# A change to a kernel

A Trainium2 kernel in Tile for eight cores. Each change is traced through the code before it is run; then its result is given, and at the end why.

## The inputs

From the reference program:

~~~python
kernel_name = 'mk_metaformer_d1_conv_nchw384_r4_bbacc4'
~~~

The reference program's inputs, by name, type and shape, before any split over the cores:

~~~text
x: bfloat16 [4, 96, 56, 56]
L0_conv_xl: bfloat16 [1]
L0_conv_qkv_w: bfloat16 [288, 96]
L0_conv_proj_w: bfloat16 [96, 96]
L0_conv_proj_b: bfloat16 [96]
L0_ffn_gate_w: bfloat16 [96, 4]
L0_ffn_gate_b: bfloat16 [4]
L0_ffn_w1: bfloat16 [4, 96, 384]
L0_ffn_b1: bfloat16 [4, 384]
L0_ffn_w2: bfloat16 [4, 384, 96]
L0_ffn_b2: bfloat16 [4, 96]
~~~

## The kernel

This version passes the check below.

~~~python
import numpy as np
import ml_dtypes
import concourse.bass as bass
import concourse.tile as tile
from concourse import mybir
from concourse.libnrt import PhysicalAddress, ArmIdentity
from concourse.replica_groups import get_dma_mask_from_physical
F32 = mybir.dt.float32
BF16 = mybir.dt.bfloat16
ALU = mybir.AluOpType
ACT = mybir.ActivationFunctionType
AX = mybir.AxisListType
C = 96
NT = 14
P = 112
NW = 49
WARM = (6, 4, 17, 1, 9, 8, 3, 3, 3, 2, 4, 3, 1, 2)
def input_shard_spec():
    return {"x": (("core_a", "core_b"), None, "hbm", None)}
def _consts():
    cols = {}
    parts = []
    off = 0
    def add(name, a):
        nonlocal off
        full = np.zeros((128, a.shape[1]), np.float32)
        full[: a.shape[0]] = a
        cols[name] = (off, off + a.shape[1], a.shape[0])
        off += a.shape[1]
        parts.append(full)
    add("c96", 96.0 * np.eye(96) - 1.0)
    add("ident", np.eye(128))
    add("ones", np.ones((128, 1)))
    p = np.arange(P)
    j = (p % 56) // 8
    k = np.arange(27) % 9
    ok = (k[None, :] >= j[:, None]) & (k[None, :] <= j[:, None] + 2)
    add("p7", (j[:, None] == np.arange(7)[None, :]) / 64.0)
    cols["early"] = (0, off, 128)
    hd = np.arange(96) // 12
    add("hm", (hd[:, None] == np.arange(8)[None, :]).astype(np.float32))
    add("dg", (np.arange(52)[:, None] // 4 == np.arange(13)[None, :]).astype(np.float32))
    add("mask", np.tile(np.where(ok, 0.0, -1e30), (1, 14)))
    g = np.zeros((6, 9))
    g[1:6, 1:8] = 1
    add("ing", g.reshape(1, 54))
    return np.concatenate(parts, 1).astype(ml_dtypes.bfloat16), cols
def kernel(tc, ins, outs):
    nc = tc.nc
    out = outs[0]
    arr, cols = _consts()
    NCC = arr.shape[1]
    ctab = nc.inline_tensor(arr, name="consttab")
    x_d = ins["x"][0].rearrange("c h w -> c (h w)")
    by_logical = {ArmIdentity(q, n=128).logical: ArmIdentity(q, n=128).pa for q in range(128)}
    with tc.sbuf_pool(name="sb", bufs=1) as sb, tc.psum_pool(name="ps", bufs=1) as ps, (
        tc.manual_schedule(
            engines={
                mybir.EngineType.PE, mybir.EngineType.Activation, mybir.EngineType.DVE
            }
        )
    ):
        nc.scalar.preload_act_table_set("natural_log_exp_and_others")
        def bank(b, name, shape, dt=F32):
            return ps.tile(shape, dt, name=name, offset=2048 * b)
        wz = sb.tile([128, 512], BF16, name="wz")
        nc.vector.memset(wz[:], 0.0)
        def warm(n, cols=512, b=7):
            w = bank(b, "warm", [128, 512])
            for _ in range(n):
                nc.tensor.matmul(
                    w[:, 0:cols], wz[:, 0:128], wz[:, 0:cols], start=True, stop=True
                )
        warm(7)
        XN = sb.tile([C, 1568], BF16, name="XN")
        cst = sb.tile([128, NCC], BF16, name="cst")
        ne = cols["early"][1]
        nc.sync.dma_start(out=XN[:, 0:784], in_=x_d[:, 0:784])
        nc.scalar.dma_start(out=XN[:, 784:], in_=x_d[:, 784:])
        nc.sync.dma_start(out=cst[:, :ne], in_=ctab[:, 0:ne])
        nc.scalar.dma_start(out=cst[:, ne:], in_=ctab[:, ne:])
        def cc(name, rows=None):
            a, b, r = cols[name]
            return cst[: (rows or r), a:b]
        qkvw = sb.tile([C, 3, C], BF16, name="qkvw")
        qv = ins["L0_conv_qkv_w"].rearrange("(h s d) c -> s h d c", s=3, d=12)
        pw = sb.tile([C, C], BF16, name="pw")
        gwt = sb.tile([C, 4], BF16, name="gwt")
        pbt = sb.tile([C, 1], BF16, name="pbt")
        gbt = sb.tile([128, 4], BF16, name="gbt")
        nc.sync.dma_start(out=gwt[:], in_=ins["L0_ffn_gate_w"][:, :])
        for s in range(3):
            nc.sync.dma_start(out=qkvw[:, s, :], in_=qv[s])
        nc.sync.dma_start(out=pw[:], in_=ins["L0_conv_proj_w"][:, :])
        nc.sync.dma_start(out=pbt[:], in_=ins["L0_conv_proj_b"].rearrange("(c o) -> c o", o=1))
        nc.sync.dma_start(
            out=gbt[:],
            in_=ins["L0_ffn_gate_b"].rearrange("(o e) -> o e", o=1).broadcast_to([128, 4]),
        )
        W1 = sb.tile([C + 1, 4, 384], BF16, name="W1")
        nc.sync.dma_start(out=W1[0:C], in_=ins["L0_ffn_w1"].rearrange("e d h -> d e h"))
        nc.sync.dma_start(
            out=W1[C : C + 1], in_=ins["L0_ffn_b1"].rearrange("(o e) h -> o e h", o=1)
        )
        W2 = sb.tile([128, 4, 3, C], BF16, name="W2")
        for e in range(4):
            nc.sync.dma_start(
                out=W2[:, e], in_=ins["L0_ffn_w2"][e].rearrange("(k p) d -> p k d", p=128)
            )
        B2 = sb.tile([65, C], BF16, name="B2")
        nc.gpsimd.memset(B2[:], 0.0)
        nc.sync.dma_start(
            out=B2[:52], in_=ins["L0_ffn_b2"][:, :].unsqueeze(0).broadcast_to([13, 4, C])
        )
        pid_sp = nc.sync.partition_id()
        pid_dve = nc.vector.partition_id()
        half = pid_dve % 2
        other = (pid_dve + 1) % 2
        def const(name, v):
            t = sb.tile([128, 1], F32, name=name)
            nc.vector.memset(t[:], v)
            return t
        eps1 = const("eps1", 1e-6)
        eps2 = const("eps2", 1e-5)
        sfp = sb.tile([C, 6, 9], BF16, name="sfp")
        nc.vector.memset(sfp[:], 0.0)
        XO = sb.tile([C, 1664], BF16, name="XO")
        AT = sb.tile([65, 1664], BF16, name="AT")
        sq2 = sb.tile([C, 1664], BF16, name="sq2")
        TT = sb.tile([C + 1, 1568], BF16, name="TT")
        for t in (XO, sq2):
            nc.gpsimd.memset(t[:, 1568:], 0.0)
        xcs = sb.tile([P, NT, 128], BF16, name="xcs")
        sq1 = sb.tile([C, 1600], BF16, name="sq1")
        Sown = sb.tile([C, 7, 2, 7], F32, name="Sown")
        nc.gpsimd.memset(Sown[:], 0.0)
        Srec = sb.tile([C, 7, 2, 7], F32, name="Srec")
        nc.gpsimd.memset(Srec[:, 0:2], 0.0)
        igt = sb.tile([C, 105], BF16, name="igt")
        nc.gpsimd.memset(igt[:, 104:105], 1.0)
        qm = sb.tile([C, 9, 36], BF16, name="qm")
        nc.gpsimd.memset(qm[:], 0.0)
        aT = sb.tile([NW, 8, 6, 9], BF16, name="aT")
        nc.gpsimd.memset(aT[:], 0.0)
        Ad = sb.tile([P, 4 * 225], BF16, name="Ad")
        nc.gpsimd.memset(Ad[:], 0.0)
        po = sb.tile([65, 105], BF16, name="po")
        poc = sb.tile([65, C], BF16, name="poc")
        MT = sb.tile([65, 128], BF16, name="MT")
        for t in (po, poc, MT):
            nc.gpsimd.memset(t[:], 0.0)
        nc.gpsimd.memset(AT[:], 0.0)
        nc.gpsimd.memset(xcs[:, :, 97:128], 0.0)
        nc.gpsimd.memset(sq1[:, 1568:], 0.0)
        nc.gpsimd.tensor_copy(igt[:, 0:96], cc("ident")[:C, :C])
        nc.gpsimd.memset(TT[C : C + 1, :], 1.0)
        Wvm = sb.tile([C, 8, C], BF16, name="Wvm")
        nc.gpsimd.tensor_tensor(
            Wvm[:],
            qkvw[:, 2, :].unsqueeze(1).broadcast_to([C, 8, C]),
            cc("hm").unsqueeze(2).broadcast_to([C, 8, C]),
            ALU.mult,
        )
        def swap(recv, pairs):
            with tc.collective(
                replica_groups=[list(range(8))], shared_outs=[recv], sems=1,
                alternate_barrier_sems=True,
            ) as col:
                (sem,) = col.sems
                for arm in tc.SwitchCoreId([mybir.EngineType.Pool], n=128):
                    rank = arm.logical % 8
                    peer = by_logical[arm.logical - rank + (rank ^ 1)]
                    for to, of in pairs:
                        col.remote_dma(
                            to, of, remote_sem=sem, pid=peer.pnc, routing_id=peer.rid,
                            dma_engine_mask=get_dma_mask_from_physical(
                                arm.pa.phys, peer.phys
                            ),
                        )
                    n = bin(get_dma_mask_from_physical(peer.phys, arm.pa.phys)).count("1")
                    col.wait_inc(sem, n * len(pairs), acquire=[recv])
        GR = ((0, 448), (448, 896), (896, 1344), (1344, 1568))
        offs = (
            (0, 448, half * 1120), (448, 448, half * 224 + 448),
            (896, 448, other * 672 + 224), (1344, 56, other * 1176 + 168),
            (1400, 168, other * 1400),
        )
        for a, n, off in offs:
            nc.vector.tensor_copy(XO[:, a : a + n], XN[:, bass.ds(off, n)])
        rs = sb.tile([P, NT], F32, name="rs")
        lnv = sb.tile([P, NT], F32, name="lnv")
        prs = sb.tile([P, NT, 7], BF16, name="prs")
        pss = bank(5, "pss", [128, NT])
        psf = bank(6, "psf", [128, 28])
        def tiles(q):
            return range(4 * q, min(4 * q + 4, NT))
        def ssum(q):
            for i in tiles(q):
                nc.tensor.matmul(
                    pss[:, i : i + 1], sq1[:, i * P : i * P + 128], cc("ones")[:C, :],
                    start=True, stop=True,
                )
        for q, (a, b) in enumerate(GR):
            n = (b - a) // P
            pxc = bank(q % 3, "pxc", [C, 512])[:, 0 : b - a]
            pxt = bank(3 + q % 2, "pxt", [128, 512])[:, 0 : 96 * n].rearrange(
                "p (t c) -> p t c", c=96
            )
            nc.tensor.matmul(pxc, cc("c96", C), XO[:, a:b], start=True, stop=True)
            for t, i in enumerate(tiles(q)):
                nc.tensor.matmul(
                    pxt[:, t, :], XO[:, i * P : i * P + 128], cc("c96", C),
                    start=True, stop=True,
                )
            nc.scalar.activation(sq1[:, a:b], pxc, ACT.Square, scale=1.0 / 96.0)
            nc.vector.tensor_scalar(
                xcs[:, 4 * q : 4 * q + n, 0:96], pxt[:P], 1.0 / 96.0, None, ALU.mult
            )
            if q > 1:
                ssum(q - 2)
        ssum(2)
        pgc = bank(1, "pgc", [C, 4])
        nc.tensor.matmul(pgc[:], cc("c96", C), gwt[:], start=True, stop=True)
        psw = bank(2, "psw", [C, 2, C])
        for s in range(2):
            nc.tensor.matmul(
                psw[:, s, :], qkvw[:, s, :], cc("ident")[:C, :C], start=True, stop=True
            )
        ssum(3)
        nc.scalar.activation(lnv[:], pss[:P], ACT.Ln, bias=eps1[:P], scale=1.0 / 96.0)
        nc.scalar.activation(rs[:], lnv[:], ACT.Exp, scale=-0.5)
        nc.scalar.activation(xcs[:, :, 96:97], lnv[:].unsqueeze(2), ACT.Exp, scale=0.5)
        nc.scalar.copy(igt[:, 96:100], pgc[:])
        wT = sb.tile([C, 2, C], BF16, name="wT")
        nc.scalar.copy(wT[:], psw[:])
        warm(WARM[0], 256)
        nc.vector.tensor_tensor(
            prs[:],
            cc("p7", P).unsqueeze(1).broadcast_to([P, NT, 7]),
            rs[:].unsqueeze(2).broadcast_to([P, NT, 7]),
            ALU.mult,
        )
        for q in (3, 2, 1, 0):
            for i in tiles(q):
                nc.tensor.matmul(
                    psf[:, 7 * q : 7 * q + 7], xcs[:, i, :], prs[:, i, :],
                    start=(i == 12), stop=True, skip_group_check=True,
                )
        sfs = sb.tile([C, 2, 7], F32, name="sfs")
        sfr = sb.tile([C, 2, 7], F32, name="sfr")
        nc.vector.tensor_copy(sfs[:], psf[:C, 14:28].rearrange("c (a b) -> c a b", b=7))
        swap(sfr[:], [(sfr[:], sfs[:])])
        nc.vector.tensor_copy(
            sfp[:, 1:4, 1:8], psf[:C, 0:21].rearrange("c (a b) -> c a b", b=7)
        )
        nc.vector.tensor_tensor(igt[:, 100:104], pgc[:], igt[:, 96:100], ALU.subtract)
        rss = sb.tile([P, NT], F32, name="rss")
        nc.vector.tensor_scalar(rss[:], rs[:], float(C) ** -0.5, None, ALU.mult)
        WV = sb.tile([C, 8, 105], BF16, name="WV")
        warm(WARM[1], 256)
        NE = 105
        psp = bank(0, "psp", [C, NE])
        nc.tensor.matmul(psp[:], pw[:], igt[:], start=True, stop=True)
        psb = bank(1, "psb", [1, NE])
        nc.tensor.matmul(psb[:], pbt[:], igt[:], start=True, stop=True)
        pT = sb.tile([C, NE], BF16, name="pT")
        nc.scalar.copy(pT[:], psp[:])
        pbe = sb.tile([1, NE], BF16, name="pbe")
        nc.scalar.copy(pbe[:], psb[:])
        nc.vector.tensor_tensor(sfp[:, 4, 1:8], sfs[:, 1, :], sfr[:, 1, :], ALU.add)
        nc.vector.tensor_copy(sfp[:, 5, 1:8], sfr[:, 0, :])
        warm(WARM[9], 256)
        E = sb.tile([P, NT, 27], F32, name="E")
        sm = sb.tile([P, NT], F32, name="sm")
        rsum = sb.tile([P, NT], F32, name="rsum")
        Ars = sb.tile([P, NT, 27], BF16, name="Ars")
        w = sb.tile([P, NT], F32, name="w")
        mx = sb.tile([P, NT], F32, name="mx")
        HG = ((0, 7), (7, 14))
        pls = []
        for g, (t0, t1) in enumerate(HG):
            n = t1 - t0
            pl = bank(3 + g, "pl", [128, 512])[:, 0 : 27 * n]
            nc.tensor.matmul(
                pl, cc("ident")[:P, :], cc("mask", P)[:, 0 : 27 * n],
                start=True, stop=True, skip_group_check=True,
            )
            pl3 = pl.rearrange("p (t k) -> p t k", k=27)
            for i in range(t0, t1):
                q = i // 4
                nc.tensor.matmul(
                    pl3[:, i - t0, :],
                    XO[:, i * P : i * P + 128],
                    sfp[:, q : q + 3, :].rearrange("c a b -> c (a b)"),
                    start=False, stop=True, skip_group_check=True,
                )
            pls.append(pl3[:P])
        pwvs = []
        for g in range(2):
            pwv = bank((2, 0)[g], "pwv", [C, 4, NE])
            for h in range(4):
                nc.tensor.matmul(
                    pwv[:, h, :], Wvm[:, 4 * g + h, :], pT[:], start=True, stop=True
                )
            pwvs.append(pwv)
        warm(WARM[2], 256)
        d = sb.tile([P, NT, 27], F32, name="d")
        def b27(a):
            return a.unsqueeze(2).broadcast_to([P, 7, 27])
        g0, g1 = (slice(a, b) for a, b in HG)
        for gs, pl3 in zip((g0, g1), pls):
            nc.vector.tensor_reduce(mx[:, gs], pl3, AX.X, ALU.max)
        for gs, pl3 in zip((g0, g1), pls):
            nc.vector.tensor_tensor(d[:, gs, :], pl3, b27(mx[:, gs]), ALU.subtract)
        for gs in (g0, g1):
            nc.vector.tensor_tensor(d[:, gs, :], d[:, gs, :], b27(rss[:, gs]), ALU.mult)
            nc.scalar.activation(E[:, gs, :], d[:, gs, :], ACT.Exp)
        nc.vector.tensor_reduce(sm[:, g0], E[:, g0, :], AX.X, ALU.add)
        nc.vector.reciprocal(rsum[:, g0], sm[:, g0])
        nc.vector.tensor_reduce(sm[:, g1], E[:, g1, :], AX.X, ALU.add)
        nc.vector.tensor_tensor(w[:, g0], rsum[:, g0], rs[:, g0], ALU.mult)
        nc.vector.reciprocal(rsum[:, g1], sm[:, g1])
        nc.vector.tensor_tensor(Ars[:, g0, :], E[:, g0, :], b27(w[:, g0]), ALU.mult)
        nc.vector.tensor_tensor(w[:, g1], rsum[:, g1], rs[:, g1], ALU.mult)
        nc.vector.tensor_tensor(Ars[:, g1, :], E[:, g1, :], b27(w[:, g1]), ALU.mult)
        pSA = bank(5, "pSA", [128, 2, 64])
        for g, (t0, t1) in enumerate(HG):
            for v in range(2):
                for i in range(t0, t1):
                    q = i // 4
                    lhs = xcs[:, i, :] if v == 0 else xcs[:, i, 96:97].broadcast_to([P, 128])
                    nc.tensor.matmul(
                        pSA[:, v, 9 * q : 9 * q + 27], lhs, Ars[:, i, :],
                        start=(i == 0 and v == 0), stop=True, skip_group_check=True,
                    )
        for g in range(2):
            nc.scalar.copy(WV[:, 4 * g : 4 * g + 4, :], pwvs[g][:])
        band = Ad[:].rearrange("p (q y) -> p q y", y=225)[:, :, 0:216].rearrange(
            "p q (t k) -> p q t k", k=54
        )[:, :, :, 0:27]
        nc.vector.tensor_tensor(
            band[:, 0:3],
            E[:, 0:12, :].rearrange("p (q t) k -> p q t k", t=4),
            rsum[:, 0:12].rearrange("p (q t) -> p q t", t=4)
            .unsqueeze(3).broadcast_to([P, 3, 4, 27]),
            ALU.mult,
        )
        nc.vector.tensor_tensor(
            band[:, 3, 0:2],
            E[:, 12:14, :],
            rsum[:, 12:14].unsqueeze(2).broadcast_to([P, 2, 27]),
            ALU.mult,
        )
        inner = (
            pSA[:C, :, 0:54].rearrange("c v (a b) -> c a v b", b=9)[:, 1:6, :, 1:8]
        )
        Ssend = sb.tile([C, 5, 2, 7], F32, name="Ssend")
        nc.vector.tensor_copy(Ssend[:, ::-1], inner)
        swap(Srec[:, 2:7], [(Srec[:, 2:7], Ssend[:])])
        nc.scalar.copy(Sown[:, 0:5, 0, :], inner[:, :, 0, :])
        nc.scalar.activation(Sown[:, 0:5, 1, :], inner[:, :, 1, :], ACT.Copy, bias=1e-12)
        B2blk = sb.tile([65, 13, C], BF16, name="B2blk")
        nc.gpsimd.tensor_tensor(
            B2blk[:],
            B2[:].unsqueeze(1).broadcast_to([65, 13, C]),
            cc("dg", 65).unsqueeze(2).broadcast_to([65, 13, C]),
            ALU.mult,
        )
        for g in range(2):
            ptr = bank((6, 0)[g], "ptr", [54, 784], BF16)
            for t in range(7):
                i = 7 * g + t
                nc.tensor.transpose(
                    ptr[:, t * P : t * P + P], Ad[:, 54 * i : 54 * i + 54], cc("ident")[:P, :P]
                )
            nc.scalar.copy(AT[:54, 784 * g : 784 * g + 784], ptr[:])
        warm(WARM[4], 256)
        St = sb.tile([C, 7, 2, 7], F32, name="St")
        nc.vector.tensor_tensor(St[:], Sown[:], Srec[:], ALU.add)
        ra = sb.tile([C, 7, 7], F32, name="ra")
        nc.vector.reciprocal(ra[:], St[:, :, 1, :])
        sft = sb.tile([C, 7, 7], BF16, name="sft")
        nc.vector.tensor_tensor(sft[:], St[:, :, 0, :], ra[:], ALU.mult)
        sfl = sft[:].rearrange("c a b -> c (a b)")
        pq = bank(1, "pq", [C, 35])
        pk = bank(2, "pk", [C, NW])
        nc.tensor.matmul(pq[:], wT[:, 0, :], sfl[:, 0:35], start=True, stop=True)
        nc.tensor.matmul(pk[:], wT[:, 1, :], sfl, start=True, stop=True)
        nc.vector.scalar_tensor_tensor(
            qm[:, 0:8, 0:35],
            pq[:].unsqueeze(1).broadcast_to([C, 8, 35]),
            12.0 ** -0.5,
            cc("hm").unsqueeze(2).broadcast_to([C, 8, 35]),
            ALU.mult, ALU.mult,
        )
        kb = sb.tile([C, NW], BF16, name="kb")
        nc.scalar.copy(kb[:], pk[:])
        VP8 = sb.tile([NW, 8, NE], BF16, name="VP8")
        for g in range(2):
            pvp = bank((3, 4)[g], "pvp", [NW, 4, NE])
            nc.tensor.matmul(
                pvp[:].rearrange("n h o -> n (h o)"), sfl,
                WV[:, 4 * g : 4 * g + 4, :].rearrange("c h o -> c (h o)"),
                start=True, stop=True,
            )
            nc.scalar.copy(VP8[:, 4 * g : 4 * g + 4, :], pvp[:])
        G = 108
        plg = bank(5, "plg", [G, 3, NW])
        for i in range(3):
            nc.tensor.matmul(
                plg[:, i, :], qm[:, 3 * i : 3 * i + 3, :].rearrange("c a b -> c (a b)"), kb[:],
                start=True, stop=True,
            )
        NTK = 13
        LCH = ((0, 512), (512, 1024), (1024, 1536), (1536, 1568))
        CH = ((0, 512), (512, 1024), (1024, 1400), (1400, 1568))
        TL = [(128 * t, 128) for t in range(10)] + [(1280, 120), (1400, 128), (1528, 40)]
        CT = ((0, 4), (4, 8), (8, 11), (11, 13))
        L = [bank((1, 2, 0)[k], f"L{k}", [C, 512]) for k in range(3)]
        sx = bank(6, "sx", [128, 512])
        pg = sx[:, 0:104].rearrange("p (t g) -> p t g", g=8)
        pxd = sx[:C, 128:160]
        pxs = [L[0][:], L[1][:], L[2][:], pxd]
        for k in range(3):
            a, b = LCH[k]
            nc.tensor.matmul(pxs[k], cc("c96", C), XO[:, a:b], start=True, stop=False)
        for t, (a, n) in enumerate(TL):
            nc.tensor.matmul(
                pg[:, t, :], XO[:, a : a + 128], igt[:, 96:104],
                start=(t == 0), stop=True, skip_group_check=True,
            )
        nc.tensor.matmul(
            pxd, cc("c96", C), XO[:, 1536:1568], start=False, stop=True, skip_group_check=True
        )
        warm(WARM[5], 256)
        amx = sb.tile([G, 3], F32, name="amx")
        nc.vector.tensor_reduce(amx[:], plg[:], AX.X, ALU.max, negate=True)
        ae = sb.tile([G, 3, NW], F32, name="ae")
        asm = sb.tile([G, 3], F32, name="asm")
        for i in range(3):
            nc.scalar.activation(
                ae[:, i, :], plg[:, i, :], ACT.Exp, bias=amx[:, i : i + 1],
                accum_out=asm[:, i : i + 1],
            )
        nc.vector.reciprocal(asm[:], asm[:])
        at = sb.tile([G, 3, NW], BF16, name="at")
        nc.vector.tensor_tensor(
            at[:], ae[:], asm[:].unsqueeze(2).broadcast_to([G, 3, NW]), ALU.mult
        )
        patA = bank(3, "patA", [NW, 2, G], BF16)
        patB = bank(4, "patB", [NW, G], BF16)
        for i in range(2):
            nc.tensor.transpose(patA[:, i, :], at[:, i, :], cc("ident")[:G, :G])
        nc.tensor.transpose(patB[:], at[:, 2, :], cc("ident")[:G, :G])
        def heads(a, n):
            return a.rearrange("n (h m) -> n h m", m=36)[:, 0:n, 0:35].rearrange(
                "n h (a b) -> n h a b", b=7
            )
        nc.vector.tensor_copy(
            aT[:, 0:6, 1:6, 1:8], heads(patA[:].rearrange("n g m -> n (g m)"), 6)
        )
        nc.scalar.copy(aT[:, 6:8, 1:6, 1:8], heads(patB[:], 2))
        ppo = bank(5, "ppo", [54, NE])
        nc.tensor.matmul(ppo[:], cc("ing"), pbe[:], start=True, stop=False)
        warm(WARM[6], 256)
        for h in (6, 7, 0, 1, 2, 3, 4, 5):
            nc.tensor.matmul(
                ppo[:], aT[:, h].rearrange("n a b -> n (a b)"), VP8[:, h, :],
                start=False, stop=(h == 5),
            )
        warm(WARM[7], 256)
        nc.vector.tensor_scalar(
            poc[:54], ppo[:, 0:96], 96.0, ppo[:, 104:105], ALU.mult, ALU.subtract
        )
        nc.scalar.copy(po[:54], ppo[:])
        H = [sb.tile([128, 3, 512], BF16, name=f"h{j}") for j in range(3)]
        bigs = {}
        def hidden(i, k, e):
            a, b = CH[k]
            bigs[i] = big = bank(3 * (i % 2), "big", [128, 3, 512])
            for j in range(3):
                nc.tensor.matmul(
                    big[:, j, 0 : b - a], W1[:, e, j * 128 : (j + 1) * 128], TT[:, a:b],
                    start=True, stop=True,
                )
        def first_half(i, k, e):
            n = CH[k][1] - CH[k][0]
            if i not in bigs:
                hidden(i, k, e)
            h = H[i % 3]
            nc.scalar.activation(h[:, :, 0:n], bigs[i][:, :, 0:n], ACT.Gelu)
            return h
        for k in (0, 1, 2):
            a, b = LCH[k]
            nc.tensor.matmul(pxs[k], poc[:], AT[:, a:b], start=False, stop=True)
        nc.tensor.matmul(
            pxd, poc[:], AT[:, 1536:1568], start=False, stop=True, skip_group_check=True
        )
        for t, (a, n) in enumerate(TL):
            nc.tensor.matmul(
                pg[:, t, :], AT[:, a : a + 128], po[:, 96:104],
                start=False, stop=True, skip_group_check=True,
            )
        x2c = sb.tile([C, 1568], BF16, name="x2c")
        def center(k):
            a, b = LCH[k]
            nc.vector.tensor_scalar(x2c[:, a:b], pxs[k], 1.0 / 96.0, None, ALU.mult)
        ln2 = sb.tile([128, NTK], F32, name="ln2")
        rsb = sb.tile([128, NTK], BF16, name="rsb")
        rsn = sb.tile([128, NTK], F32, name="rsn")
        px5 = bank(5, "px5", [128, 512])
        pssa = bank(7, "pssa", [128, 4])
        pssb = px5[:, 0:9]
        def square(k):
            a, b = LCH[k]
            nc.scalar.activation(sq2[:, a:b], pxs[k], ACT.Square, scale=1.0 / 96.0)
        def var(t0, t1, dst):
            for t in range(t0, t1):
                a = TL[t][0]
                nc.tensor.matmul(
                    dst[:, t - t0 : t - t0 + 1], sq2[:, a : a + 128], cc("ones")[:C, :],
                    start=True, stop=True,
                )
        def rstd(t0, t1, src):
            nc.scalar.activation(
                ln2[:, t0:t1], src, ACT.Ln, bias=eps2[:], scale=1.0 / 96.0
            )
            nc.scalar.activation(rsb[:, t0:t1], ln2[:, t0:t1], ACT.Exp, scale=-0.5)
        def spread(k):
            la, lb = LCH[k]
            for t, (a, n) in enumerate(TL):
                lo, hi = max(a, la), min(a + n, lb)
                if lo < hi:
                    nc.tensor.matmul(
                        prb[k][:, lo - la : hi - la],
                        rsb[:, t : t + 1].broadcast_to([128, C]),
                        cc("ident")[:, lo - a : hi - a], start=True, stop=True,
                    )
        def t4(name):
            return sb.tile([128, NTK, 4], F32, name=name)
        def b14(a):
            return a.unsqueeze(2).broadcast_to([128, NTK, 4])
        def norm(k):
            a, b = LCH[k]
            nc.vector.tensor_tensor(TT[0:C, a:b], prb[k][:, : b - a], x2c[:, a:b], ALU.mult)
        square(0)
        center(1)
        var(0, 4, pssa)
        square(2)
        nc.vector.tensor_tensor(sq2[:, 512:1024], x2c[:, 512:1024], x2c[:, 512:1024], ALU.mult)
        nc.scalar.activation(
            ln2[:, 0:4], pssa[:], ACT.Ln, bias=eps2[:], scale=1.0 / 96.0
        )
        square(3)
        nc.scalar.activation(rsb[:, 0:4], ln2[:, 0:4], ACT.Exp, scale=-0.5)
        nc.scalar.activation(x2c[:, 1024:1536], pxs[2], ACT.Copy, scale=1.0 / 96.0)
        warm(WARM[10], 256, 3)
        var(4, 13, pssb)
        center(0)
        center(3)
        prb = [bank((3, 4, 7)[k], f"prb{k}", [C, 512]) for k in range(3)]
        prb.append(px5[:C, 64:96])
        spread(0)
        rstd(4, 13, pssb)
        nc.scalar.activation(rsn[:], ln2[:], ACT.Exp, scale=-0.5)
        nc.scalar.preload_act_table_set("gelu_and_others")
        g0 = t4("g0")
        nc.vector.tensor_copy(g0[:], pg[:, :, 0:4])
        g1 = t4("g1")
        nc.vector.tensor_tensor(g1[:], pg[:, :, 4:8], g0[:], ALU.add)
        norm(0)
        warm(WARM[8], 256, 4)
        spread(1)
        spread(3)
        warm(WARM[12], 256, 6)
        hidden(0, 0, 0)
        spread(2)
        warm(WARM[13], 256, 6)
        nc.vector.scalar_tensor_tensor(
            g1[:], g1[:], 1.0 / 96.0, b14(rsn[:]), ALU.mult, ALU.mult
        )
        norm(3)
        nc.vector.tensor_tensor(
            g1[:], g1[:], gbt[:].unsqueeze(1).broadcast_to([128, NTK, 4]), ALU.add
        )
        gm = sb.tile([128, NTK], F32, name="gm")
        nc.vector.tensor_reduce(gm[:], g1[:], AX.X, ALU.max)
        nc.vector.tensor_tensor(g1[:], g1[:], b14(gm[:]), ALU.subtract)
        th = t4("th")
        nc.scalar.activation(th[:], g1[:], ACT.Tanh, scale=0.5)
        g2 = t4("g2")
        gm2 = sb.tile([128, NTK], F32, name="gm2")
        nc.vector.tensor_scalar(g2[:], g1[:], 0.0, -1e30, ALU.is_ge, ALU.mult)
        norm(1)
        nc.vector.tensor_tensor(g2[:], g2[:], g1[:], ALU.add)
        rd = t4("rd")
        nc.vector.tensor_scalar(rd[:], th[:], -1.0, 1.0, ALU.mult, ALU.add)
        nc.vector.tensor_reduce(gm2[:], g2[:], AX.X, ALU.max)
        nc.vector.reciprocal(rd[:], rd[:])
        g3 = t4("g3")
        nc.vector.tensor_tensor(g3[:], g1[:], b14(gm2[:]), ALU.is_ge)
        ge = t4("ge")
        nc.vector.scalar_tensor_tensor(ge[:], th[:], 1.0, rd[:], ALU.add, ALU.mult)
        gz = sb.tile([128, NTK], F32, name="gz")
        nc.vector.tensor_reduce(gz[:], ge[:], AX.X, ALU.add)
        nc.vector.tensor_tensor(g2[:], g3[:], ge[:], ALU.mult)
        gs2 = sb.tile([128, NTK], F32, name="gs2")
        nc.vector.tensor_reduce(gs2[:], g2[:], AX.X, ALU.add)
        nc.vector.scalar_tensor_tensor(gs2[:], gz[:], 1e-9, gs2[:], ALU.mult, ALU.add)
        nc.vector.reciprocal(gs2[:], gs2[:])
        norm(2)
        M = t4("M")
        nc.vector.tensor_tensor(M[:], g2[:], b14(gs2[:]), ALU.mult)
        Mb = sb.tile([128, NTK, 4], BF16, name="Mb")
        nc.vector.tensor_copy(Mb[:], M[:])
        GA = ((0, 448), (448, 896), (896, 1400), (1400, 1568))
        land = [sb.tile([C, 8, b - a], BF16, name=f"land{g}") for g, (a, b) in enumerate(GA)]
        small = [1]
        def sbank(name, shape, dt=F32):
            small[0] ^= 1
            return bank(6 + small[0], name, shape, dt)
        def gate_bias():
            pmt = bank(7, "pmt", [52, 128], BF16)
            nc.tensor.transpose(pmt[:], Mb[:].rearrange("p t e -> p (t e)"), cc("ident"))
            nc.vector.tensor_copy(MT[:52], pmt[:])
        acc = {}
        def second_half(k, e, h):
            if e == 0:
                acc[k] = (
                    sb.tile([128, 4, C], F32, name="acc", tag="acc", bufs=2),
                    sb.tile([128, 4, C], BF16, name="accb", tag="accb", bufs=2),
                )
            ac, acb = acc[k]
            py = sbank("py", [128, 4, C])
            t0, t1 = CT[k]
            for t in range(t0, t1):
                a, m = TL[t]
                c0 = a - CH[k][0]
                for j in range(3):
                    nc.tensor.matmul(
                        py[:, t - t0, :], h[:, j, c0 : c0 + 128], W2[:, e, j, :],
                        start=(j == 0), stop=(j == 2),
                    )
            for t in range(t0, t1):
                m = TL[t][1]
                u = t - t0
                gcol = M[:m, t, e : e + 1]
                if e == 0:
                    nc.vector.tensor_scalar(ac[:m, u, :], py[:m, u, :], gcol, None, ALU.mult)
                else:
                    dst = acb if e == 3 else ac
                    nc.vector.scalar_tensor_tensor(
                        dst[:m, u, :], py[:m, u, :], gcol, ac[:m, u, :], ALU.mult, ALU.add
                    )
        def finish(k):
            a, b = CH[k]
            acb = acc[k][1]
            pf = sbank("pf", [C, 512])
            t0, t1 = CT[k]
            nc.tensor.matmul(
                pf[:, : b - a], po[:, 0:96], AT[:, a:b], start=True, stop=True,
                skip_group_check=True,
            )
            for t in range(t0, t1):
                m = TL[t][1]
                c0 = TL[t][0] - a
                nc.tensor.matmul(
                    pf[:, c0 : c0 + m], B2blk[:, t, :], MT[:, :m],
                    start=False, stop=True, skip_group_check=True,
                )
            for t in range(t0, t1):
                m = TL[t][1]
                c0 = TL[t][0] - a
                nc.tensor.matmul(
                    pf[:, c0 : c0 + m], acb[:m, t - t0, :], cc("ident")[:m, :m],
                    start=False, stop=True, skip_group_check=True,
                )
            for g, (ga, gb) in enumerate(GA):
                lo, hi = max(a, ga), min(b, gb)
                if lo < hi:
                    nc.vector.tensor_tensor(
                        land[g][:, 0, lo - ga : hi - ga], pf[:, lo - a : hi - a],
                        XO[:, lo:hi], ALU.add,
                    )
        steps = [(k, e) for k in range(4) for e in range(4)]
        hs = {}
        for i in range(len(steps) + 2):
            if i < len(steps):
                hs[i] = first_half(i, *steps[i])
            if i >= 3 and steps[i - 3][1] == 3:
                finish(steps[i - 3][0])
            if i >= 2:
                second_half(*steps[i - 2], hs[i - 2])
            if i == 4:
                gate_bias()
        finish(3)
        others = [t[:, 1:8] for t in land]
        with tc.collective(
            replica_groups=[list(range(8))], shared_outs=others, sems=4
        ) as col:
            sems = col.sems
            for arm in tc.SwitchCoreId([mybir.EngineType.Pool], n=128):
                rank = arm.logical % 8
                base = arm.logical - rank
                dst = by_logical[base]
                if rank == 0:
                    col.wait_entry_barrier(synchronizes=others)
                for g, (a, b) in enumerate(GA):
                    if rank == 0:
                        tot = sum(
                            bin(get_dma_mask_from_physical(
                                by_logical[base + q].phys, dst.phys)).count("1")
                            * (2 if g == 2 and q % 2 else 1)
                            for q in range(1, 8)
                        )
                        col.wait_inc(sems[g], tot, acquire=[others[g]])
                        continue
                    mask = get_dma_mask_from_physical(arm.pa.phys, dst.phys)
                    parts = ((448, 504, 0), (0, 448, 56)) if g == 2 and rank % 2 else (
                        (0, b - a, 0),
                    )
                    for lo, hi, at_ in parts:
                        col.remote_dma(
                            land[g][:, rank, at_ : at_ + hi - lo], land[g][:, 0, lo:hi],
                            remote_sem=sems[g], pid=dst.pnc, routing_id=dst.rid,
                            dma_engine_mask=mask,
                        )
            o = out.rearrange("i c h w -> c i (h w)")
            for g, (a, b) in enumerate(GA[:3]):
                lv = land[g][:].rearrange("c (i h) t -> c i h t", h=2)
                for hh in range(2):
                    d = a if hh == 0 else 3136 - b
                    nc.sync.dma_start(
                        out=o[:, :, d : d + b - a], in_=lv[:, :, hh, :], cond=(pid_sp == 0)
                    )
            nc.sync.dma_start(
                out=o[:, :, 1400:1736],
                in_=land[3][:].rearrange("c (i h) t -> c i (h t)", h=2),
                cond=(pid_sp == 0),
            )
~~~

## The check

Each version is built for the chip and then run in the instruction-level simulator with its race detector on. The run must end, and the outputs must be finite and agree with the reference within bounds. A version can fail by a data race, a semaphore race, a deadlock, NaN or inf, wrong values, a read of memory that it has not written, or a refusal by the build. The simulator fills memory that was never written with NaN and refuses most reads of bytes that still belong to an earlier tile. Tile gives a tile its slot at its first write; tiles of one tag take their slots in the order in which the code first writes them, while other ready work may be reordered; a deadlock over slots is found when the kernel is built.

## Change 1, to the kernel above

~~~diff
--- before.py
+++ after.py
@@ -39,7 +39,6 @@
     cols["early"] = (0, off, 128)
     hd = np.arange(96) // 12
     add("hm", (hd[:, None] == np.arange(8)[None, :]).astype(np.float32))
-    add("dg", (np.arange(52)[:, None] // 4 == np.arange(13)[None, :]).astype(np.float32))
     add("mask", np.tile(np.where(ok, 0.0, -1e30), (1, 14)))
     g = np.zeros((6, 9))
     g[1:6, 1:8] = 1
@@ -107,10 +106,9 @@
             nc.sync.dma_start(
                 out=W2[:, e], in_=ins["L0_ffn_w2"][e].rearrange("(k p) d -> p k d", p=128)
             )
-        B2 = sb.tile([65, C], BF16, name="B2")
-        nc.gpsimd.memset(B2[:], 0.0)
+        B2 = sb.tile([128, 4, C], BF16, name="B2")
         nc.sync.dma_start(
-            out=B2[:52], in_=ins["L0_ffn_b2"][:, :].unsqueeze(0).broadcast_to([13, 4, C])
+            out=B2[:], in_=ins["L0_ffn_b2"][:, :].unsqueeze(0).broadcast_to([128, 4, C])
         )
         pid_sp = nc.sync.partition_id()
         pid_dve = nc.vector.partition_id()
@@ -146,8 +144,7 @@
         nc.gpsimd.memset(Ad[:], 0.0)
         po = sb.tile([65, 105], BF16, name="po")
         poc = sb.tile([65, C], BF16, name="poc")
-        MT = sb.tile([65, 128], BF16, name="MT")
-        for t in (po, poc, MT):
+        for t in (po, poc):
             nc.gpsimd.memset(t[:], 0.0)
         nc.gpsimd.memset(AT[:], 0.0)
         nc.gpsimd.memset(xcs[:, :, 97:128], 0.0)
@@ -359,13 +356,6 @@
         swap(Srec[:, 2:7], [(Srec[:, 2:7], Ssend[:])])
         nc.scalar.copy(Sown[:, 0:5, 0, :], inner[:, :, 0, :])
         nc.scalar.activation(Sown[:, 0:5, 1, :], inner[:, :, 1, :], ACT.Copy, bias=1e-12)
-        B2blk = sb.tile([65, 13, C], BF16, name="B2blk")
-        nc.gpsimd.tensor_tensor(
-            B2blk[:],
-            B2[:].unsqueeze(1).broadcast_to([65, 13, C]),
-            cc("dg", 65).unsqueeze(2).broadcast_to([65, 13, C]),
-            ALU.mult,
-        )
         for g in range(2):
             ptr = bank((6, 0)[g], "ptr", [54, 784], BF16)
             for t in range(7):
@@ -418,7 +408,7 @@
         CT = ((0, 4), (4, 8), (8, 11), (11, 13))
         L = [bank((1, 2, 0)[k], f"L{k}", [C, 512]) for k in range(3)]
         sx = bank(6, "sx", [128, 512])
-        pg = sx[:, 0:104].rearrange("p (t g) -> p t g", g=8)
+        pg = sx[:, 0:117].rearrange("p (t g) -> p t g", g=9)
         pxd = sx[:C, 128:160]
         pxs = [L[0][:], L[1][:], L[2][:], pxd]
         for k in range(3):
@@ -426,7 +416,7 @@
             nc.tensor.matmul(pxs[k], cc("c96", C), XO[:, a:b], start=True, stop=False)
         for t, (a, n) in enumerate(TL):
             nc.tensor.matmul(
-                pg[:, t, :], XO[:, a : a + 128], igt[:, 96:104],
+                pg[:, t, :], XO[:, a : a + 128], igt[:, 96:105],
                 start=(t == 0), stop=True, skip_group_check=True,
             )
         nc.tensor.matmul(
@@ -498,7 +488,7 @@
         )
         for t, (a, n) in enumerate(TL):
             nc.tensor.matmul(
-                pg[:, t, :], AT[:, a : a + 128], po[:, 96:104],
+                pg[:, t, :], AT[:, a : a + 128], po[:, 96:105],
                 start=False, stop=True, skip_group_check=True,
             )
         x2c = sb.tile([C, 1568], BF16, name="x2c")
@@ -566,6 +556,8 @@
         nc.scalar.preload_act_table_set("gelu_and_others")
         g0 = t4("g0")
         nc.vector.tensor_copy(g0[:], pg[:, :, 0:4])
+        mean = sb.tile([128, NTK], F32, name="mean")
+        nc.vector.tensor_scalar(mean[:], pg[:, :, 8], 1.0 / 96.0, None, ALU.mult)
         g1 = t4("g1")
         nc.vector.tensor_tensor(g1[:], pg[:, :, 4:8], g0[:], ALU.add)
         norm(0)
@@ -611,18 +603,33 @@
         norm(2)
         M = t4("M")
         nc.vector.tensor_tensor(M[:], g2[:], b14(gs2[:]), ALU.mult)
-        Mb = sb.tile([128, NTK, 4], BF16, name="Mb")
-        nc.vector.tensor_copy(Mb[:], M[:])
-        GA = ((0, 448), (448, 896), (896, 1400), (1400, 1568))
-        land = [sb.tile([C, 8, b - a], BF16, name=f"land{g}") for g, (a, b) in enumerate(GA)]
+        base = sb.tile([128, NTK, C], F32, name="base")
+        baseb = sb.tile([128, 4, C], BF16, name="baseb")
+        for t, (_, m) in enumerate(TL):
+            bt = base[:m, t]
+            nc.gpsimd.tensor_scalar(
+                bt, B2[:m, 0], M[:m, t, 0:1], mean[:m, t : t + 1], ALU.mult, ALU.add
+            )
+            for e in range(1, 4):
+                to = baseb[:m, t] if e == 3 and t < 4 else bt
+                nc.gpsimd.scalar_tensor_tensor(
+                    to, B2[:m, e], M[:m, t, e : e + 1], bt, ALU.mult, ALU.add
+                )
+        L0 = [sb.tile([C, 4, b - a], BF16, name=f"land{g}") for g, (a, b) in enumerate(CH[:3])]
+        L1 = [sb.tile([C, 4, n], BF16, name=f"back{g}") for g, n in enumerate((448, 448, 504))]
+        LM = sb.tile([C, 4, 336], BF16, name="middle")
+        def staged(k):
+            return L0[k][:, 0, :] if k < 3 else LM[:, 0, 0:168]
+        pieces = (
+            ((0, 448, 0, 0), (448, 512, 1, 0)),
+            ((0, 384, 1, 64), (384, 512, 2, 56)),
+            ((0, 320, 2, 184), (320, 376, 2, 0)),
+            ((0, 168, 3, 168),),
+        )
         small = [1]
         def sbank(name, shape, dt=F32):
             small[0] ^= 1
             return bank(6 + small[0], name, shape, dt)
-        def gate_bias():
-            pmt = bank(7, "pmt", [52, 128], BF16)
-            nc.tensor.transpose(pmt[:], Mb[:].rearrange("p t e -> p (t e)"), cc("ident"))
-            nc.vector.tensor_copy(MT[:52], pmt[:])
         acc = {}
         def second_half(k, e, h):
             if e == 0:
@@ -645,43 +652,29 @@
                 m = TL[t][1]
                 u = t - t0
                 gcol = M[:m, t, e : e + 1]
-                if e == 0:
+                if e == 0 and k == 0:
                     nc.vector.tensor_scalar(ac[:m, u, :], py[:m, u, :], gcol, None, ALU.mult)
                 else:
                     dst = acb if e == 3 else ac
+                    prev = base[:m, t, :] if e == 0 else ac[:m, u, :]
                     nc.vector.scalar_tensor_tensor(
-                        dst[:m, u, :], py[:m, u, :], gcol, ac[:m, u, :], ALU.mult, ALU.add
+                        dst[:m, u, :], py[:m, u, :], gcol, prev, ALU.mult, ALU.add
                     )
         def finish(k):
             a, b = CH[k]
             acb = acc[k][1]
             pf = sbank("pf", [C, 512])
             t0, t1 = CT[k]
-            nc.tensor.matmul(
-                pf[:, : b - a], po[:, 0:96], AT[:, a:b], start=True, stop=True,
-                skip_group_check=True,
-            )
-            for t in range(t0, t1):
-                m = TL[t][1]
-                c0 = TL[t][0] - a
-                nc.tensor.matmul(
-                    pf[:, c0 : c0 + m], B2blk[:, t, :], MT[:, :m],
-                    start=False, stop=True, skip_group_check=True,
-                )
-            for t in range(t0, t1):
-                m = TL[t][1]
-                c0 = TL[t][0] - a
-                nc.tensor.matmul(
-                    pf[:, c0 : c0 + m], acb[:m, t - t0, :], cc("ident")[:m, :m],
-                    start=False, stop=True, skip_group_check=True,
-                )
-            for g, (ga, gb) in enumerate(GA):
-                lo, hi = max(a, ga), min(b, gb)
-                if lo < hi:
-                    nc.vector.tensor_tensor(
-                        land[g][:, 0, lo - ga : hi - ga], pf[:, lo - a : hi - a],
-                        XO[:, lo:hi], ALU.add,
+            for part in ((baseb, acb) if k == 0 else (acb,)):
+                for t in range(t0, t1):
+                    m = TL[t][1]
+                    c0 = TL[t][0] - a
+                    nc.tensor.matmul(
+                        pf[:, c0 : c0 + m], part[:m, t - t0, :], cc("ident")[:m, :m],
+                        start=(t == t0 and (k > 0 or part is baseb)), stop=True,
+                        skip_group_check=True,
                     )
+            nc.vector.tensor_tensor(staged(k), pf[:, : b - a], x2c[:, a:b], ALU.add)
         steps = [(k, e) for k in range(4) for e in range(4)]
         hs = {}
         for i in range(len(steps) + 2):
@@ -691,50 +684,61 @@
                 finish(steps[i - 3][0])
             if i >= 2:
                 second_half(*steps[i - 2], hs[i - 2])
-            if i == 4:
-                gate_bias()
         finish(3)
-        others = [t[:, 1:8] for t in land]
+        places = [t[:, 1:4] for t in L0] + [t[:] for t in L1]
+        places += [LM[:, 0, 168:336], LM[:, 1:4, :]]
+        def place(d, img, lo, n):
+            t = L1[d] if d < 3 else LM
+            return t[:, img, lo : lo + n]
+        arrived = []
+        for k in range(4):
+            got = [L0[k][:, 1:4]] if k < 3 else [LM[:, 0, 168:336], LM[:, 1:4, :]]
+            if k < 3:
+                got += [L1[d][:, :, lo : lo + n1 - n0] for n0, n1, d, lo in pieces[k]]
+            arrived.append(got)
         with tc.collective(
-            replica_groups=[list(range(8))], shared_outs=others, sems=4
+            replica_groups=[list(range(8))], shared_outs=places, sems=4
         ) as col:
             sems = col.sems
             for arm in tc.SwitchCoreId([mybir.EngineType.Pool], n=128):
                 rank = arm.logical % 8
-                base = arm.logical - rank
-                dst = by_logical[base]
+                first = arm.logical - rank
+                dst = by_logical[first]
+                img = rank // 2
                 if rank == 0:
-                    col.wait_entry_barrier(synchronizes=others)
-                for g, (a, b) in enumerate(GA):
+                    col.wait_entry_barrier(synchronizes=places)
+                for k in range(4):
                     if rank == 0:
                         tot = sum(
                             bin(get_dma_mask_from_physical(
-                                by_logical[base + q].phys, dst.phys)).count("1")
-                            * (2 if g == 2 and q % 2 else 1)
+                                by_logical[first + q].phys, dst.phys)).count("1")
+                            * (len(pieces[k]) if q % 2 else 1)
                             for q in range(1, 8)
                         )
-                        col.wait_inc(sems[g], tot, acquire=[others[g]])
+                        col.wait_inc(sems[k], tot, acquire=arrived[k])
                         continue
                     mask = get_dma_mask_from_physical(arm.pa.phys, dst.phys)
-                    parts = ((448, 504, 0), (0, 448, 56)) if g == 2 and rank % 2 else (
-                        (0, b - a, 0),
-                    )
-                    for lo, hi, at_ in parts:
+                    if rank % 2:
+                        moves = [
+                            (place(d, img, lo, n1 - n0), staged(k)[:, n0:n1])
+                            for n0, n1, d, lo in pieces[k]
+                        ]
+                    elif k < 3:
+                        moves = [(L0[k][:, img, :], staged(k))]
+                    else:
+                        moves = [(LM[:, img, 0:168], staged(k))]
+                    for to, of in moves:
                         col.remote_dma(
-                            land[g][:, rank, at_ : at_ + hi - lo], land[g][:, 0, lo:hi],
-                            remote_sem=sems[g], pid=dst.pnc, routing_id=dst.rid,
+                            to, of, remote_sem=sems[k], pid=dst.pnc, routing_id=dst.rid,
                             dma_engine_mask=mask,
                         )
             o = out.rearrange("i c h w -> c i (h w)")
-            for g, (a, b) in enumerate(GA[:3]):
-                lv = land[g][:].rearrange("c (i h) t -> c i h t", h=2)
-                for hh in range(2):
-                    d = a if hh == 0 else 3136 - b
-                    nc.sync.dma_start(
-                        out=o[:, :, d : d + b - a], in_=lv[:, :, hh, :], cond=(pid_sp == 0)
-                    )
-            nc.sync.dma_start(
-                out=o[:, :, 1400:1736],
-                in_=land[3][:].rearrange("c (i h) t -> c i (h t)", h=2),
-                cond=(pid_sp == 0),
-            )
+            for k in range(3):
+                a, b = CH[k]
+                nc.sync.dma_start(out=o[:, :, a:b], in_=L0[k][:], cond=(pid_sp == 0))
+                d = (2688, 2240, 1736)[k]
+                n = (448, 448, 504)[k]
+                nc.sync.dma_start(
+                    out=o[:, :, d : d + n], in_=L1[k][:], cond=(pid_sp == 0)
+                )
+            nc.sync.dma_start(out=o[:, :, 1400:1736], in_=LM[:], cond=(pid_sp == 0))
~~~

### Trace

1. Diff in order.
 - Constant `dg` is dropped, so `mask` and `ing` move down 13 columns.
 - `B2` becomes [128,4,96] and its memset goes.
 - `MT`, `B2blk`, `Mb` and `gate_bias` go.
 - `pg` widens from 8 to 9 columns per tile, with both matmul loops on `96:105`.
 - New `mean`, and new Pool-built `base` and `baseb`.
 - `land` is replaced by `L0`, `L1`, `LM` and `pieces`.
 - `second_half` seeds from `base` for k>0.
 - `finish` drops the `po` and bias matmuls and adds `x2c` instead of `XO`.
 - The last collective and the output DMAs are re-indexed.

2. Constants and removed names. `cols` is rebuilt from `off`, so every `cc(...)` slice follows; `early` ends before `hm` and keeps its value. `dg`, `MT`, `Mb`, `B2blk` have no readers left. `po`, still in the memset loop, keeps rows 54..64 zero.

3. Is `B2` fully written? `out=B2[:]` covers 128 partitions of [4,96] from a stride-0 broadcast source; a repeated source is allowed. The removed memset protected rows 52..64, which no longer exist in that role. Closed.

4. Bank 6. `pg = sx[:, 0:117]` is 13*9 columns, and `pxd` starts at 128, so they stay disjoint. Tile t=0 has `start=True`, which clears the bank's bits; tiles 1..12 find their bits clear and overwrite. `pxd`'s first matmul comes after and overwrites too. The second loop adds with start=False. The Trainium skill's PSUM page states this rule: bits are cleared per bank and quadrant, and a write without the flag adds or overwrites by the bit. Columns 9t..9t+8 are distinct per t.

5. Does column 8 mean the channel sum? `igt[:,104:105]` is memset to 1.0 on Pool, so XO times it sums the 96 channels. Through `psp`, `pwv`, `pvp` and `ppo`, width 105 carries the projected sum, and `po[:54]` copies all 105 columns. `poc` already subtracts `ppo[:,104:105]`, confirming the meaning. The last tile reads 1528..1655, inside 1664, with zero tails in XO and AT. `mean` is then sum/96, finite in every row.

6. Is `mean` read before bank 6 is reused? The DVE read sits after the `g0` copy; `warm(WARM[12],256,6)` is a later tile in bank 6, which already had to wait for `g1`'s read of `pg`, traced after the `mean` read on DVE. Tile tracks the new read as another accessor of `sx`, so the release includes it. No order cycle: `norm(0)` needs `spread(0)`, which is issued earlier on PE, and `center(0)`, which is earlier on DVE.

7. Pool operations. Operands are `B2` (bf16), `M` and `mean` (f32 [m,1] scalars of one dtype), and `base`, all SBUF; Pool touches no PSUM. At t=0: tensor_scalar gives B2[0]*M0+mean; e=1,2 update `bt` in place; e=3 writes `baseb[:,0]`. At t=4, e=3 writes `base`. At t=12, m=40. In-place access is the same element in and out. Each core reads its own 16 partitions, and Tile orders Pool after Pool. Whether the builder takes `scalar_tensor_tensor` on gpsimd is a residual question: the passing code uses only `tensor_tensor`, copies and memsets there, and the Trainium skill does not say. No printed line refuses it.

8. `second_half`. For k=0,e=0 the product alone goes to `ac`; for k=1,e=0 `prev = base[:m,4..7,:]`, written with all four terms. k=2 takes tiles 8..10, k=3 tiles 11..12. One PSUM input, `py`, plus one SBUF input. Each bias is added once: k=0 through `baseb`, others through `base`.

9. `finish`. k=0: `baseb` at t=0 has start=True; t=1..3 overwrite cleared columns; then four `acb` matmuls have start=False and add. k=1: start at t=4 only, other tiles overwrite. Columns covered: 512, 512, 128+128+120=376, 128+40=168, each equal to b-a. No column is read unwritten.

10. Value. `x2c` is the centered x plus attention, scaled by 1/96; all LCH ranges are written by `center(0)`, `center(1)`, the ACT copy and `center(3)`. Adding `mean` restores the residual, replacing XO + `po` times AT. Rounding is a few bf16 steps on values of residual size. Deleting the `po` matmul from `pf` therefore loses nothing.

11. Pool waits against PE and DVE. `base` needs `M` and `mean` only, both ahead of the expert loop's DVE work. PE waits for `baseb` at i=6. Pool's earlier work, the setup memsets, the `igt` copy, `Wvm` and the two swaps, does not depend on later work. No cycle.

12. Geometry for odd ranks. XO 0:448 holds global 2688.., 448:896 holds 2240.., 896:1344 holds 1792.., 1344:1400 holds 1736.., 1400:1568 holds 1568... Destinations `back0/1/2` begin at 2688, 2240, 1736.
 - k=0: 448 go to back0; XO 448..511 to back1 at 0.
 - k=1: XO 512..895 to back1 at 64; XO 896..1023 to back2 at 56.
 - k=2: XO 1024..1343 to back2 at 56+128=184, ending 504; XO 1344..1399 at 0.
 - k=3: LM at 168, global 1568.
 All bytes of `L1` images 0..3 are met once, from ranks 1, 3, 5, 7. Even ranks 2, 4, 6 fill images 1..3 of `L0` and the first 168 of LM; rank 0 writes its own.

13. Semaphores. For k=0..2 an odd rank sends two pieces and `tot` counts `len(pieces[k])`=2 times the mask bits; k=3 counts one. Even ranks count one. Rank 0 sends nothing. Each k has its own semaphore.

14. Does an output DMA leave early? back1 needs k=0 and k=1: `arrived[0]` has 0:64 and `arrived[1]` has 64:448, so its read depends on both waits. back2 depends on 56:184, 184:504 and 0:56. LM's two regions are in `arrived[3]`, and its local part is `finish(3)`'s write. `places` excludes every staged source. `L1` is first written only by the collective, as `sfr` is in the first swap, which is built that way.

15. Space: landings total 25088 bytes before and after; the rest grows about 3.5 KiB, with large tiles far below the limit.

16. Forecast: no fault found. The riskiest new access is the read of `L1[1]` and `L1[2]`, filled under several semaphores; `col.wait_inc(sems[k], tot, acquire=arrived[k])` closes it. What remains is builder acceptance of the Pool operation and of acquiring sub-regions of shared outputs.

Verdict before the run: it passes the check (chance of passing: 75 in 100).

### Result

The version was refused by the build.

~~~text
ValueError: I-1173: Engine Pool is invalid for TensorScalarPtr instruction. Must be DVE. A scalar_tensor_tensor runs only on the Vector engine (DVE), and the compiler refuses the program. Use nc.vector.scalar_tensor_tensor
~~~

## Trying a fix

The message refuses an engine choice: I-1173 says that a scalar_tensor_tensor, built as a TensorScalarPtr instruction, runs only on DVE. The change's loop over TL calls `nc.gpsimd.scalar_tensor_tensor` for `e in range(1, 4)`, three per tile over 13 tiles, 39 in all; every other call of that name is on `nc.vector`. Step 7 had left its acceptance open. The preceding `nc.gpsimd.tensor_scalar` comes earlier in the code and is not the operation named. A repair must form `B2 * M + bt` from operations Pool may take: a `tensor_scalar` product into a float32 scratch, then a `tensor_tensor` add into `to`. Moving the call to DVE would also do, but would abandon the change's Pool-built bias.

~~~diff
--- before.py
+++ after.py
@@ -606,4 +606,5 @@
         base = sb.tile([128, NTK, C], F32, name="base")
         baseb = sb.tile([128, 4, C], BF16, name="baseb")
+        prod = sb.tile([128, C], F32, name="prod")
         for t, (_, m) in enumerate(TL):
             bt = base[:m, t]
@@ -613,7 +614,8 @@
             for e in range(1, 4):
                 to = baseb[:m, t] if e == 3 and t < 4 else bt
-                nc.gpsimd.scalar_tensor_tensor(
-                    to, B2[:m, e], M[:m, t, e : e + 1], bt, ALU.mult, ALU.add
-                )
+                nc.gpsimd.tensor_scalar(
+                    prod[:m], B2[:m, e], M[:m, t, e : e + 1], None, ALU.mult
+                )
+                nc.gpsimd.tensor_tensor(to, prod[:m], bt, ALU.add)
         L0 = [sb.tile([C, 4, b - a], BF16, name=f"land{g}") for g, (a, b) in enumerate(CH[:3])]
         L1 = [sb.tile([C, 4, n], BF16, name=f"back{g}") for g, n in enumerate((448, 448, 504))]
~~~

No scalar_tensor_tensor remains on Pool, and the product and sum stay float32 until the last write. The scratch adds 384 bytes per partition; Tile orders its reuse, and each row stays with the same partition. The main risks are a refusal of the pointer-scalar `tensor_scalar` on Pool, whose acceptance is inferred only from its earlier place, and a fault in the sub-region acquires of the last collective that the refusal hid. Chance of passing: 77 in 100.

The patched version passed the check.

The run confirms that Pool takes `tensor_scalar` with pointer scalars and the `tensor_tensor` add, and that the acquires of sub-regions raise no fault; the patched version was not run on a chip. The patch cures the fault and keeps the bias on Pool. It gives up the fused form: 78 instructions replace 39, through the single scratch `prod`, which chains their order. `nc.vector.scalar_tensor_tensor` was the other place to mend, untried.

## Why change 1 failed

The rule that decides the case comes from the build's message: a scalar_tensor_tensor belongs to the Vector engine alone. It is a rule about the kind of instruction, so one occurrence is enough, whatever the shapes, data or order. Before the change the bias went through `B2blk`, made by a Pool `tensor_tensor`, and a matmul with `MT` on PE, so these lines never asked Pool for the fused form.

On a chip. The build refuses this version, so no program exists and nothing reaches a chip.

The trace in hindsight. Step 7 went wrong. It quoted the right operation, noted that the passing code uses "only `tensor_tensor`, copies and memsets there", and then ended with "No printed line refuses it". The absence of a printed refusal does not show that the build accepts the operation. Memory, dtypes and in-place access were checked, while whether Pool has the instruction at all was left open as a residual question. The printed evidence leaned the other way for this one operation: the first kernel puts each of its `scalar_tensor_tensor` calls on `nc.vector`. That does not prove the refusal; the message does. A per-partition scalar operand was not the obstacle, since the patched version uses `nc.gpsimd.tensor_scalar` with such operands and passes. Step 16 carried the doubt forward and still forecast a pass; its other doubt, about acquiring sub-regions, is settled by the patched version's pass.

Step 15's growth is close. `base` alone is 13*96*4 = 4992 bytes per partition and `baseb` 768; `B2` grows by 576 and `mean` adds 52. Against that go `B2blk` 2496, `MT` 256, `Mb` 104 and the 13 `dg` columns of `cst` 26, so the net is 3506 bytes, about 3.4 KiB, a little under the step's figure. The equal landing total, 25088 bytes, holds.

To carry over. When a change moves arithmetic to another engine, check first that this engine has that instruction: a `scalar_tensor_tensor` is refused on Pool and must be on the Vector engine, however legal its operands are.
